# A change to a kernel

A Trainium2 kernel in Tile for eight cores. Each change is traced through the code before it is run; then its result is given, and at the end why.

## The inputs

From the reference program:

~~~python
kernel_name = 'mk_flamingo_gated_d1_seqx_r4_0f1a32'
~~~

The reference program's inputs, by name, type and shape, before any split over the cores:

~~~text
x: bfloat16 [2, 1024, 256]
ctx_1024: bfloat16 [2, 77, 256]
g_xattn: bfloat16 [1]
g_ffn: bfloat16 [1]
L0_xattn_Wq: bfloat16 [256, 256]
L0_xattn_bq: bfloat16 [256]
L0_xattn_Wk: bfloat16 [256, 256]
L0_xattn_bk: bfloat16 [256]
L0_xattn_Wv: bfloat16 [256, 256]
L0_xattn_bv: bfloat16 [256]
L0_xattn_Wo: bfloat16 [256, 256]
L0_xattn_bo: bfloat16 [256]
L0_ffn_w_gate: bfloat16 [704, 256]
L0_ffn_w_up: bfloat16 [704, 256]
L0_ffn_w_down: bfloat16 [256, 704]
~~~

## The kernel

This version passes the check below.

~~~python
import math
from contextlib import ExitStack
import concourse.bass as bass
import concourse.tile as tile
from concourse import mybir
F32 = mybir.dt.float32
BF = mybir.dt.bfloat16
F16 = mybir.dt.float16
U16 = mybir.dt.uint16
A = mybir.AluOpType
AF = mybir.ActivationFunctionType
AX = mybir.AxisListType
ET = mybir.EngineType
GROUPS = [list(range(8))]
RND = 1.5 * 2.0**32
QS = 2.0**14
def input_shard_spec():
    return {
        "x": ("core_a", ("core_b", "hbm"), None),
        "ctx_1024": ("core_a", None, None),
        "L0_ffn_w_gate": (("core_a", "core_b", "hbm"), None),
        "L0_ffn_w_up": (("core_a", "core_b", "hbm"), None),
        "L0_ffn_w_down": (("core_a", "core_b", "hbm"), None),
    }
def kernel(tc, ins, outs):
    nc = tc.nc
    v, s, g, t, sy = nc.vector, nc.scalar, nc.gpsimd, nc.tensor, nc.sync
    x = ins["x"][:, :, :].rearrange("o (t p) d -> p (o t) d", p=128)
    out = outs[0][:, :, :].flatten().rearrange("(r t p d) -> t p r d", t=2, p=128, d=256)
    lowp = nc.allow_low_precision(reason="bf16 quantization scales")
    GH = [list(range(0, 6)), list(range(6, 12)), list(range(12, 16))]
    GB = [0, 96, 160]
    with (
        tc.tile_pool(name="sb", bufs=1) as P,
        tc.tile_pool(name="w2", bufs=4) as P2,
        tc.tile_pool(name="ps", bufs=1, space=bass.MemoryType.PSUM) as PS,
        lowp,
    ):
        def mm(o, l, r, start=True, stop=True, **kw):
            t.matmul(o, lhsT=l, rhs=r, start=start, stop=stop, **kw)
        def mmx(o, l, r, start=False):
            mm(o, l, r, start=start, stop=True, skip_group_check=True)
        def T(shape, dt, name):
            return PS.tile(shape, dt, name=name, tag="T", bufs=3)
        def X(shape, dt, name):
            return PS.tile(shape, dt, name=name, tag="X1", bufs=1)
        def B(shape, dt, name):
            return psb[0].tile(shape, dt, name=name, tag="S", bufs=psb[1])
        psb_stack = ExitStack()
        psb = [psb_stack.enter_context(tc.tile_pool(name="psb", bufs=1, space=bass.MemoryType.PSUM)), 2]
        def split_banks():
            psb_stack.close()
            psb[:] = [psb_stack.enter_context(tc.tile_pool(name="psg", bufs=1, space=bass.MemoryType.PSUM)), 4]
        s.preload_act_table_set("natural_log_exp_and_others")
        stack = ExitStack()
        stack.enter_context(tc.manual_schedule(engines={ET.DVE, ET.Activation, ET.PE, ET.SP, ET.Pool}))
        def wload(eng, nm):
            w = P.tile([128, 2, 256], BF, name=nm)
            eng.dma_start(w[:], ins["L0_xattn_" + nm][:, :].rearrange("(k p) d -> p k d", p=128))
            return w
        rows = P.tile([128, 3, 256], BF, name="rows")
        def bload(eng, i, nm):
            eng.dma_start(rows[:, i, :], ins["L0_xattn_" + nm][:].unsqueeze(0).broadcast_to([128, 256]))
        xs = P.tile([128, 2, 256], BF, name="xs")
        ctx = P.tile([128, 256], BF, name="ctx")
        wgu = P.tile([128, 2, 256], BF, name="wgu")
        wd = P.tile([128, 352], BF, name="wd")
        wo = P.tile([128, 3, 256], BF, name="wo")
        woc = P.tile([128, 3, 256], BF, name="woc")
        wom = P.tile([128, 3], F32, name="wom")
        xc = P.tile([128, 2, 256], BF, name="xc")
        gl = P.tile([128, 2], BF, name="gl")
        sy.dma_start(xs[:], x)
        s.dma_start(ctx[:77, :], ins["ctx_1024"][:, :, :].rearrange("o p d -> p (o d)"))
        wk = wload(sy, "Wk")
        bload(sy, 0, "bk")
        wq = wload(sy, "Wq")
        bload(sy, 1, "bq")
        sy.dma_start(wgu[:88, 0, :], ins["L0_ffn_w_gate"][:, :])
        sy.dma_start(wgu[:88, 1, :], ins["L0_ffn_w_up"][:, :])
        wv = wload(sy, "Wv")
        for h in range(2):
            sy.dma_start(wd[32 * h : 32 * h + 32, :], ins["L0_ffn_w_down"][:, 352 * h : 352 * h + 352])
        sy.dma_start(wo[:, :2], ins["L0_xattn_Wo"][:, :].rearrange("(k p) d -> p k d", p=128))
        c128 = P.tile([128, 128], BF, name="c128")
        v.memset(c128[:], 1.0 / 128)
        kT = P.tile([128, 3, 77], BF, name="kT")
        v.memset(kT[96:128], 1.0)
        vaug = P.tile([128, 16, 17], BF, name="vaug")
        v.memset(vaug[:, :, 16:17], 1.0)
        v.memset(wd[64:128, :], 0.0)
        neg = P.tile([128, 2], F32, name="neg")
        v.memset(neg[:], -1.0)
        lnk = P.tile([128, 1], F32, name="lnk")
        v.memset(lnk[:], math.log(1e-12 * QS))
        eps = P.tile([128, 1], F32, name="eps")
        v.memset(eps[:], 1e-5)
        kfl = 1e-12 * QS
        half = P.tile([128, 2], F32, name="half")
        v.memset(half[:, 0:1], -0.5)
        v.memset(half[:, 1:2], 0.5)
        ident = P.tile([128, 128], BF, name="ident")
        g.memset(ident[:], 0.0)
        g.affine_select(out=ident[:], in_=ident[:], compare_op=A.not_equal, fill=1.0, base=0, pattern=[[-1, 128]], channel_multiplier=1)
        m6 = P.tile([128, 6, 1], BF, name="m6")
        g.memset(m6[:], 1.0)
        g.affine_select(out=m6[:96], in_=m6[:96], compare_op=A.is_ge, fill=0.0, base=0, pattern=[[-16, 6], [0, 1]], channel_multiplier=1)
        g.affine_select(out=m6[:96], in_=m6[:96], compare_op=A.is_ge, fill=0.0, base=15, pattern=[[16, 6], [0, 1]], channel_multiplier=-1)
        g.affine_select(out=m6[96:128], in_=m6[96:128], compare_op=A.is_equal, fill=0.0, base=0, pattern=[[-1, 6], [0, 1]], channel_multiplier=1)
        mxp = P.tile([128, 6, 128], BF, name="mxp")
        g.memset(mxp[:], 0.0)
        bload(g, 2, "bv")
        g.dma_start(gl[:, 0:1], ins["g_xattn"][:].unsqueeze(0).broadcast_to([128, 1]))
        g.dma_start(wo[:, 2, :], ins["L0_xattn_bo"][:].unsqueeze(0).broadcast_to([128, 256]))
        g.dma_start(gl[:, 1:2], ins["g_ffn"][:].unsqueeze(0).broadcast_to([128, 1]))
        mask = P.tile([128, 6, 77], BF, name="mask")
        s.copy(mask[:], m6[:].broadcast_to([128, 6, 77]))
        def warm(n):
            wm = B([128, 128], F32, "wm")
            for _ in range(n):
                mm(wm[:], c128[:], c128[:])
        def quant(src_red, src_j, np_, n, nb, guard, tag, parts=1, eng=None, trail=True):
            am = P2.tile([128, n, nb], F32, name="am_" + tag)
            v.tensor_reduce(am[:np_], src_red, axis=AX.X, op=A.max, apply_absolute_value=True)
            yield
            sc = P2.tile([128, n, nb], BF, name="sc_" + tag)
            v.tensor_scalar(sc[:np_], am[:np_], QS / 6.0, guard() if callable(guard) else guard, A.mult, A.max)
            yield
            iv = P2.tile([128, n, nb], BF, name="iv_" + tag)
            v.reciprocal(iv[:np_], sc[:np_])
            yield
            q = P2.tile([128, n, 16, nb], F16, name="q_" + tag)
            qi = P2.tile([128, n, 16, nb], F16, name="qi_" + tag)
            o = P2.tile([128, n, 16, nb], BF, name="o_" + tag)
            js = [slice(16 * i // parts, 16 * (i + 1) // parts) for i in range(parts)]
            bc = [np_, n, 16 // parts, nb]
            for j in js:
                (eng or v).tensor_tensor(q[:np_, :, j], src_j[:, :, j], iv[:np_].unsqueeze(2).broadcast_to(bc), A.mult)
            yield
            for j in js:
                v.tensor_scalar(qi[:np_, :, j].bitcast(U16), q[:np_, :, j].bitcast(U16), RND, -RND, A.add, A.add)
            yield
            for j in js:
                v.tensor_tensor(o[:np_, :, j], qi[:np_, :, j], sc[:np_].unsqueeze(2).broadcast_to(bc), A.mult)
            if trail:
                yield
            return o
        evg = P.tile([128, 8, 4, 88], BF, name="evg")
        evd = P.tile([128, 8, 4, 64], BF, name="evd")
        mg = P.tile([128, 4, 88], BF, name="mg")
        md = P.tile([128, 4, 64], BF, name="md")
        tg = P.tile([128, 2], F32, name="tg")
        def gu_quant():
            og = yield from quant(wgu[:88].rearrange("p u (b j) -> p u b j", j=16), wgu[:88].rearrange("p u (b j) -> p u j b", j=16), 88, 2, 16, 1e-12 * QS, "g", eng=g)
            yield
            pg = X([128, 4, 88], BF, "pg")
            ogf = og[:88].rearrange("p u j b -> p u (j b)")
            for u in range(2):
                for k in range(2):
                    t.transpose(pg[:, 2 * u + k, :], ogf[:, u, k * 128 : k * 128 + 128], ident[:88, :88])
            yield
            v.tensor_copy(mg[:], pg[:])
        def run(gen, n=99):
            for _ in range(n):
                if next(gen, 0) == 0:
                    return
        def both(a, b):
            la = lb = 1
            while la or lb:
                la = la and next(a, 0) != 0
                lb = lb and next(b, 0) != 0
        def both2(a, b, n):
            for _ in range(n):
                run(a, 1)
                run(b, 1)
        gq = gu_quant()
        mv1 = P.tile([128, 2, 2], F32, name="mv1")
        r1 = P.tile([128, 2, 1], F32, name="r1")
        ln1 = P.tile([128, 2, 1], F32, name="ln1")
        xn = P.tile([128, 2, 256], BF, name="xn")
        xnT = P.tile([128, 2, 256], BF, name="xnT")
        kmask = P.tile([128, 16, 77], BF, name="kmask")
        qT = P.tile([128, 3, 256], BF, name="qT")
        def ln1_act(tt):
            s.activation(ln1[:, tt], mv1[:, tt, 1:2], AF.Ln, bias=eps[:], scale=1.0)
            s.activation(r1[:, tt], ln1[:, tt], AF.Exp, scale=-0.5)
        def make_kmask(eng, gi):
            n, h0 = len(GH[gi]), GH[gi][0]
            eng.tensor_tensor(kmask[:, h0 : h0 + n], kT[:, gi, :].unsqueeze(1).broadcast_to([128, n, 77]), mask[:, 6 - n :], A.mult)
        def k_proj(g0, n, pk):
            for i in range(n):
                ms = slice(GB[g0 + i], GB[g0 + i] + 96)
                for k in range(2):
                    mm(pk[:96, i, :77], wk[:, k, ms], ctxT[:, k, :], start=(k == 0), stop=False)
                mm(pk[:96, i, :77], rows[:, 0, ms], c128[:, :77], start=False)
            s.copy(kT[:96, g0 : g0 + n], pk[:96, :n, :77])
        def x_tr(tt):
            px = T([128, 2, 128], BF, "px")
            for k in range(2):
                t.transpose(px[:, k, :], xn[:, tt, k * 128 : k * 128 + 128], ident[:])
            s.copy(xnT[:, :, tt * 128 : tt * 128 + 128], px[:])
        pqs = {}
        def q_evac(tt):
            s.copy(qT[:96, :, tt * 128 : tt * 128 + 128], pqs[tt][:96])
        def q_proj(tt, g0, n, pq, evac=True):
            ts_ = slice(tt * 128, tt * 128 + 128)
            for i in range(n):
                ms = slice(GB[g0 + i], GB[g0 + i] + 96)
                mm(pq[:96, i], rows[:, 1, ms], c128[:], start=True, stop=False)
                for k in range(2):
                    mm(pq[:96, i], wq[:, k, ms], xnT[:, k, ts_], start=False, stop=(k == 1))
            if evac:
                s.copy(qT[:96, g0 : g0 + n, ts_], pq[:96])
            pqs[tt] = pq
        for tt in range(2):
            st = P2.tile([128, 6], F32, name="st")
            v.bn_stats(st[:], xs[:, tt, :])
            v.bn_aggr(mv1[:, tt, :], st[:])
        warm(20)
        pt = T([128, 2, 128], BF, "pt")
        for k in range(2):
            t.transpose(pt[:, k, :77], ctx[:77, k * 128 : k * 128 + 128], ident[:77, :77])
        warm(6)
        ctxT = P.tile([128, 2, 77], BF, name="ctxT")
        s.copy(ctxT[:], pt[:, :, :77])
        for tt in range(2):
            ln1_act(tt)
            v.tensor_scalar(xc[:, tt, :], xs[:, tt, :], mv1[:, tt, 0:1], None, A.subtract)
            v.tensor_scalar(xn[:, tt, :], xs[:, tt, :], mv1[:, tt, 0:1], r1[:, tt, :], A.subtract, A.mult)
        k_proj(2, 1, T([128, 1, 78], F32, "pk"))
        make_kmask(g, 2)
        k_proj(0, 2, B([128, 2, 78], F32, "pk"))
        make_kmask(v, 0)
        make_kmask(g, 1)
        x_tr(0)
        x_tr(1)
        run(gq, 3)
        q_proj(0, 2, 1, T([128, 1, 128], F32, "pq"))
        q_proj(0, 0, 2, B([128, 2, 128], F32, "pq"))
        def d_quant():
            od = yield from quant(
                wd[:].rearrange("p (o b j) -> p o b j", o=1, j=16),
                wd[:].rearrange("p (o b j) -> p o j b", o=1, j=16), 128, 1, 22, 1e-12 * QS, "d", eng=g)
            yield
            pd = T([128, 4, 128], BF, "pd")
            odf = od[:].rearrange("p o j b -> p (o j b)")
            for k in range(4):
                t.transpose(pd[:88, k, :], odf[:, k * 88 : k * 88 + 88], ident[:])
            yield
            s.activation(md[:88], pd[:88, :, :64], AF.Copy, scale=tg[:88, 1:2])
        def gather(dst, src):
            with tc.collective(replica_groups=GROUPS, shared_outs=[dst], sems=1) as cc:
                n = cc.remote_dma_broadcast_einops(dst, src, remote_sem=cc.sems[0], repeat="R p k f -> S p R k f")
                cc.wait_inc(cc.sems[0], n, acquire=[dst])
        c128g = P.tile([128, 128], BF, name="c128g")
        x1s = []
        def tanh_g():
            eg = P.tile([128, 2], F32, name="eg")
            s.activation(eg[:], gl[:], AF.Exp, scale=2.0)
            ei = P.tile([128, 2], F32, name="ei")
            g.tensor_scalar(eg[:], eg[:], 1.0, 1.0, A.add, A.mult)
            g.tensor_tensor(ei[:], eg[:], neg[:], A.pow)
            g.tensor_scalar(tg[:], ei[:], -2.0, 1.0, A.mult, A.add)
            g.tensor_scalar(c128g[:], c128[:], tg[:, 0:1], 1.0, A.mult, A.mult)
        pvs = []
        def v_proj():
            pv = X([128, 256], F32, "pv")
            for k in range(2):
                mm(pv[:77, :], ctxT[:, k, :], wv[:, k, :], start=(k == 0), stop=False)
            yield
            mm(pv[:77, :], c128[:, :77], rows[:, 2, :], start=False)
            pvs.append(pv)
        def v_evac():
            s.copy(vaug[:77, :, :16], pvs[0][:77, :].rearrange("p (h d) -> p h d", h=16))
        def wo_mean(i):
            if i == 1:
                v.tensor_scalar(woc[:, i, :], wo[:, i, :], -1.0 / 256, 0.0, A.mult, A.add, accum_out=wom[:, i : i + 1])
            else:
                s.activation(woc[:, i, :], wo[:, i, :], AF.Copy, scale=-1.0 / 256, accum_out=wom[:, i : i + 1])
        def centre_wo():
            g.tensor_tensor(woc[:], wo[:], wom[:].unsqueeze(2).broadcast_to([128, 3, 256]), A.add)
        cs = {}
        def c_base(tt, pool):
            cs[tt] = pool([128, 256], F32, "c1" if tt else "c0")
            mmx(cs[tt][:], ident[:], xc[:, tt, :], start=True)
            mmx(cs[tt][:], c128g[:], woc[:, 2, :])
        def x1_all():
            x1 = X([128, 2, 256], F32, "x1")
            x1s.append(x1)
            mmx(x1[:], ident[:], xs[:], start=True)
            mmx(x1[:], c128g[:], wo[:, 2:3, :].broadcast_to([128, 2, 256]))
            yield
            for tt in range(2):
                for k in range(2):
                    mmx(x1[:, tt, :], oT[:, k, tt * 128 : tt * 128 + 128], wo[:, k, :])
        sms, pms, exs, avs, obs = {}, {}, {}, {}, {}
        units = [(0, 2), (0, 0), (0, 1), (1, 0), (1, 1), (1, 2)]
        def att_sm(u):
            tt, gi = units[u]
            ts_, n, h0 = slice(tt * 128, tt * 128 + 128), len(GH[gi]), GH[gi][0]
            sms[u] = T([128, n, 77], F32, "sm")
            mm(sms[u][:], qT[:96, gi, ts_], kmask[:96, h0 : h0 + n, :])
        def att_max(u):
            n = len(GH[units[u][1]])
            v.tensor_reduce(mxp[:, u, 102 - n : 102], sms[u][:], axis=AX.X, op=A.max, negate=True)
        def att_pm(u):
            tt, gi = units[u]
            pm = T([128, 128], BF, "pm")
            t.transpose(pm[:], mxp[:, u, :], ident[:])
            pms[u] = pm
        def att_cp(u):
            tt, gi = units[u]
            pm = pms[u]
            (s.copy if u < 2 else v.tensor_copy)(qT[96:128, gi, tt * 128 : tt * 128 + 128], pm[96:128, :])
        def att_ss(u):
            tt, gi = units[u]
            ts_, n, h0 = slice(tt * 128, tt * 128 + 128), len(GH[gi]), GH[gi][0]
            ss = B([128, 8, 128], F32, "ss")
            for i in range(n):
                mm(ss[:77, i, :], kmask[:, h0 + i, :], qT[:, gi, ts_])
            ex = P2.tile([128, 6, 128], BF, name="ex")
            s.activation(ex[:77, :n], ss[:77, :n], AF.Exp, scale=0.25)
            exs[u] = ex
        def att_c(u):
            tt, gi = units[u]
            n, h0 = len(GH[gi]), GH[gi][0]
            if u % 3 == 0:
                avs[tt] = T([128, 16, 17], F32, "av")
            for i in range(n):
                mm(avs[tt][:, h0 + i, :], exs[u][:77, i, :], vaug[:77, h0 + i, :])
        oT = P.tile([128, 2, 256], BF, name="oT")
        def att_o(tt):
            av = avs[tt]
            rs = P2.tile([128, 16, 1], F32, name="rs")
            v.reciprocal(rs[:], av[:, :, 16:17])
            yield
            ob = P2.tile([128, 16, 16], BF, name="ob")
            v.scalar_tensor_tensor(ob[:], av[:, :, :16], tg[:, 0:1], rs[:].broadcast_to([128, 16, 16]), A.mult, A.mult)
            obs[tt] = ob
            yield
        def att_x(tt):
            ts_ = slice(tt * 128, tt * 128 + 128)
            po = T([128, 2, 128], BF, "po")
            obf = obs[tt][:].rearrange("p h d -> p (h d)")
            for k in range(2):
                t.transpose(po[:, k, :], obf[:, k * 128 : k * 128 + 128], ident[:])
            yield
            v.tensor_copy(oT[:, :, ts_], po[:])
            yield
            for k in range(2):
                mmx(cs[tt][:], oT[:, k, ts_], woc[:, k, :])
        eout = P.tile([128, 2, 8, 256], BF, name="eout")
        rrs, xqTs, hbs, hTs, hts = {}, {}, {}, {}, {}
        junk = P.tile([128, 256], BF, name="junk")
        def var2(tt):
            ssq = P2.tile([128, 1], F32, name="ssq")
            s.activation(junk[:], cs[tt][:], AF.Square, accum_out=ssq[:])
            rr = P2.tile([128, 2], F32, name="rr")
            if tt == 0:
                lv = P2.tile([128, 1], F32, name="lv")
                s.activation(lv[:], ssq[:], AF.Ln, bias=eps[:], scale=1.0 / 256)
                s.activation(rr[:, 1:2], lv[:], AF.Exp, bias=lnk[:], scale=0.5)
                s.activation(rr[:, 0:1], lv[:], AF.Exp, scale=-0.5)
            else:
                w = P2.tile([128, 1], F32, name="w")
                g.tensor_scalar(w[:], ssq[:], kfl * kfl / 256, kfl * kfl * 1e-5, A.mult, A.add)
                g.tensor_tensor(rr[:, 1:2], w[:], half[:, 1:2], A.pow)
                g.tensor_tensor(rr[:, 0:1], w[:], half[:, 0:1], A.pow)
                g.tensor_scalar(rr[:, 0:1], rr[:, 0:1], kfl, 1.0, A.mult, A.mult)
            rrs[tt] = rr
        def x_quant(tt):
            xq = yield from quant(
                cs[tt][:].rearrange("p (o b j) -> p o b j", o=1, j=16),
                cs[tt][:].rearrange("p (o b j) -> p o j b", o=1, j=16), 128, 1, 16, lambda: rrs[tt][:, 1:2], "x")
            yield
            pxq = T([128, 2, 128], BF, "pxq")
            xqf = xq[:].rearrange("p o j b -> p (o j b)")
            for k in range(2):
                t.transpose(pxq[:, k, :], xqf[:, k * 128 : k * 128 + 128], ident[:])
            yield
            xqT = P2.tile([128, 2, 128], BF, name="xqT")
            s.copy(xqT[:], pxq[:])
            xqTs[tt] = xqT
        def gate_up(tt, cp):
            gs = []
            for u in range(2):
                gu = B([128, 512], F32, "gu")
                gs.append(gu)
                for k in range(2):
                    mm(gu[:, :352], xqTs[tt][:, k, :], evg[:, 4 * cp : 4 * cp + 4, 2 * u + k, :], start=(k == 0), stop=(k == 1))
            yield
            sg = P2.tile([128, 16, 22], BF, name="sg")
            s.activation(sg[:], gs[0][:, :352].rearrange("p (b j) -> p j b", j=16), AF.Silu, scale=rrs[tt][:, 0:1])
            yield
            up = P2.tile([128, 16, 22], BF, name="up")
            s.activation(up[:], gs[1][:, :352].rearrange("p (b j) -> p j b", j=16), AF.Copy, scale=rrs[tt][:, 0:1])
            hbs[tt, cp] = (sg, up)
        def h_chain(tt, cp):
            sg, up = hbs[tt, cp]
            last = (tt, cp) == (1, 1)
            hb = P2.tile([128, 1, 16, 22], BF, name="hb")
            v.tensor_tensor(hb[:, 0], up[:], sg[:], A.mult)
            yield
            o = yield from quant(hb[:].rearrange("p c j b -> p c b j"), hb[:], 128, 1, 22, 1e-12 * QS, "h", 2 if last else 1, trail=False)
            of = o[:].rearrange("p c j b -> p (c j b)")
            hT = P2.tile([128, 4, 128], BF, name="hT")
            hTs[tt, cp] = hT
            for e in range(2 if tt else 1):
                ks = range(2 * e, 2 * e + 2) if tt else range(4)
                ph = (B if tt else T)([128, len(ks), 128], BF, "ph")
                for i, k in enumerate(ks):
                    t.transpose(ph[:88, i, :], of[:, k * 88 : k * 88 + 88], ident[:])
                (v.tensor_copy if last and e else s.copy)(hT[:88, ks[0] : ks[-1] + 1], ph[:88])
            yield
        def down(tt, cp):
            for jq in range(4):
                mmx(x1s[0][:, tt, :], hTs[tt, cp][:88, jq], evd[:88, :, jq, 32 * cp : 32 * cp + 32])
        def tail_halves(tt):
            ot = P2.tile([128, 256], BF, name="ot")
            s.copy(ot[:], x1s[0][:, tt])
            with tc.collective(replica_groups=GROUPS, shared_outs=[eout[:, tt]], sems=2) as cc:
                n = []
                for e in range(2):
                    ps = slice(64 * e, 64 * e + 64)
                    n.append(cc.remote_dma_broadcast_einops(eout[ps, tt], ot[ps], remote_sem=cc.sems[e], repeat="R p f -> S p R f"))
                for e in range(2):
                    ps = slice(64 * e, 64 * e + 64)
                    cc.wait_inc(cc.sems[e], n[e], acquire=[eout[ps, tt]])
                    sy.dma_start(out[tt][ps], eout[ps, tt])
        dq = d_quant()
        vp, o0, o1, a0, a1 = v_proj(), att_o(0), att_o(1), att_x(0), att_x(1)
        att_sm(0)
        att_sm(1)
        q_proj(1, 0, 3, B([128, 3, 128], F32, "pq"), False)
        run(gq, 1)
        tanh_g()
        wo_mean(2)
        wo_mean(0)
        att_max(0)
        att_pm(0)
        att_cp(0)
        q_evac(1)
        att_sm(2)
        att_max(1)
        run(vp)
        att_pm(1)
        att_cp(1)
        att_ss(0)
        v_evac()
        att_max(2)
        att_sm(3)
        wo_mean(1)
        centre_wo()
        run(gq, 1)
        att_pm(2)
        att_cp(2)
        att_ss(1)
        att_sm(4)
        att_ss(2)
        att_max(3)
        att_pm(3)
        run(gq, 1)
        att_cp(3)
        att_ss(3)
        att_max(4)
        att_sm(5)
        run(gq, 2)
        att_c(0)
        att_c(1)
        att_pm(4)
        att_cp(4)
        att_max(5)
        att_c(2)
        att_ss(4)
        run(o0, 1)
        att_pm(5)
        att_cp(5)
        run(o0)
        run(gq)
        gather(evg[:], mg[:])
        att_ss(5)
        run(a0, 1)
        att_c(3)
        c_base(0, X)
        run(a0, 1)
        run(dq, 3)
        att_c(4)
        run(a0)
        var2(0)
        att_c(5)
        q0, q1 = x_quant(0), x_quant(1)
        split_banks()
        s.preload_act_table_set("silu_and_others")
        c_base(1, T)
        warm(8)
        run(dq, 1)
        run(o1, 1)
        run(q0, 1)
        run(o1)
        run(q0, 2)
        run(a1, 1)
        warm(4)
        run(a1, 1)
        run(a1)
        var2(1)
        run(q0, 2)
        warm(8)
        run(q0, 2)
        run(q1, 1)
        run(q0)
        run(dq, 2)
        run(q1, 1)
        xa = x1_all()
        run(xa, 1)
        g00, g01, g10, g11 = (gate_up(tt, cp) for tt in range(2) for cp in range(2))
        run(g00)
        run(g01, 1)
        run(q1, 3)
        hc = {"A": h_chain(0, 0)}
        run(hc["A"], 1)
        run(q1, 2)
        run(dq, 2)
        run(xa)
        run(g01)
        run(q1)
        run(dq)
        gather(evd[:88], md[:88])
        run(g10)
        run(g11)
        for n, tt, cp in (("B", 0, 1), ("C", 1, 0), ("D", 1, 1)):
            hc[n] = h_chain(tt, cp)
        for n in "ABABABABABAB":
            run(hc[n], 1)
        for n in "CB":
            run(hc[n], 1)
        down(0, 0)
        down(0, 1)
        tail_halves(0)
        warm(14)
        for n in "CDCCDCDCDCDDD":
            run(hc[n], 1)
        down(1, 0)
        down(1, 1)
        tail_halves(1)
        stack.close()
        psb_stack.close()
~~~

## The check

Each version is built for the chip and then run in the instruction-level simulator with its race detector on. The run must end, and the outputs must be finite and agree with the reference within bounds. A version can fail by a data race, a semaphore race, a deadlock, NaN or inf, wrong values, a read of memory that it has not written, or a refusal by the build. The simulator fills memory that was never written with NaN and refuses most reads of bytes that still belong to an earlier tile. Tile gives a tile its slot at its first write; tiles of one tag take their slots in the order in which the code first writes them, while other ready work may be reordered; a deadlock over slots is found when the kernel is built.

## Change 1, to the kernel above

~~~diff
--- before.py
+++ after.py
@@ -132,23 +132,24 @@
             q = P2.tile([128, n, 16, nb], F16, name="q_" + tag)
             qi = P2.tile([128, n, 16, nb], F16, name="qi_" + tag)
             o = P2.tile([128, n, 16, nb], BF, name="o_" + tag)
-            js = [slice(16 * i // parts, 16 * (i + 1) // parts) for i in range(parts)]
-            bc = [np_, n, 16 // parts, nb]
+            js = [slice(0, 16)] if parts == 1 else [slice(0, 12), slice(12, 16)]
             for j in js:
-                (eng or v).tensor_tensor(q[:np_, :, j], src_j[:, :, j], iv[:np_].unsqueeze(2).broadcast_to(bc), A.mult)
+                (eng or v).tensor_tensor(q[:np_, :, j], src_j[:, :, j], iv[:np_].unsqueeze(2).broadcast_to([np_, n, j.stop - j.start, nb]), A.mult)
             yield
             for j in js:
                 v.tensor_scalar(qi[:np_, :, j].bitcast(U16), q[:np_, :, j].bitcast(U16), RND, -RND, A.add, A.add)
             yield
             for j in js:
-                v.tensor_tensor(o[:np_, :, j], qi[:np_, :, j], sc[:np_].unsqueeze(2).broadcast_to(bc), A.mult)
+                v.tensor_tensor(o[:np_, :, j], qi[:np_, :, j], sc[:np_].unsqueeze(2).broadcast_to([np_, n, j.stop - j.start, nb]), A.mult)
             if trail:
                 yield
             return o
         evg = P.tile([128, 8, 4, 88], BF, name="evg")
-        evd = P.tile([128, 8, 4, 64], BF, name="evd")
+        evd = P.tile([128, 8, 3, 64], BF, name="evd")
+        CH = [slice(0, 128), slice(128, 256), slice(256, 352)]
         mg = P.tile([128, 4, 88], BF, name="mg")
-        md = P.tile([128, 4, 64], BF, name="md")
+        md = P.tile([128, 3, 64], BF, name="md")
+        g.memset(md[96:128, 2], 0.0)
         tg = P.tile([128, 2], F32, name="tg")
         def gu_quant():
             og = yield from quant(wgu[:88].rearrange("p u (b j) -> p u b j", j=16), wgu[:88].rearrange("p u (b j) -> p u j b", j=16), 88, 2, 16, 1e-12 * QS, "g", eng=g)
@@ -242,12 +243,13 @@
                 wd[:].rearrange("p (o b j) -> p o b j", o=1, j=16),
                 wd[:].rearrange("p (o b j) -> p o j b", o=1, j=16), 128, 1, 22, 1e-12 * QS, "d", eng=g)
             yield
-            pd = T([128, 4, 128], BF, "pd")
-            odf = od[:].rearrange("p o j b -> p (o j b)")
-            for k in range(4):
-                t.transpose(pd[:88, k, :], odf[:, k * 88 : k * 88 + 88], ident[:])
-            yield
-            s.activation(md[:88], pd[:88, :, :64], AF.Copy, scale=tg[:88, 1:2])
+            pd = T([128, 3, 64], BF, "pd")
+            odf = od[:64].rearrange("p o j b -> p (o j b)")
+            for k, c in enumerate(CH):
+                t.transpose(pd[: c.stop - c.start, k, :], odf[:, c], ident[:64, :64])
+            yield
+            s.activation(md[:, :2], pd[:, :2], AF.Copy, scale=tg[:, 1:2])
+            s.activation(md[:96, 2], pd[:96, 2], AF.Copy, scale=tg[:96, 1:2])
         def gather(dst, src):
             with tc.collective(replica_groups=GROUPS, shared_outs=[dst], sems=1) as cc:
                 n = cc.remote_dma_broadcast_einops(dst, src, remote_sem=cc.sems[0], repeat="R p k f -> S p R k f")
@@ -403,18 +405,20 @@
             yield
             o = yield from quant(hb[:].rearrange("p c j b -> p c b j"), hb[:], 128, 1, 22, 1e-12 * QS, "h", 2 if last else 1, trail=False)
             of = o[:].rearrange("p c j b -> p (c j b)")
-            hT = P2.tile([128, 4, 128], BF, name="hT")
+            hT = P2.tile([128, 3, 128], BF, name="hT")
             hTs[tt, cp] = hT
-            for e in range(2 if tt else 1):
-                ks = range(2 * e, 2 * e + 2) if tt else range(4)
-                ph = (B if tt else T)([128, len(ks), 128], BF, "ph")
-                for i, k in enumerate(ks):
-                    t.transpose(ph[:88, i, :], of[:, k * 88 : k * 88 + 88], ident[:])
-                (v.tensor_copy if last and e else s.copy)(hT[:88, ks[0] : ks[-1] + 1], ph[:88])
+            for k0, k1 in ((0, 2), (2, 3)) if tt else ((0, 3),):
+                ph = (B if tt else T)([128, k1 - k0, 128], BF, "ph")
+                for k in range(k0, k1):
+                    n = CH[k].stop - CH[k].start
+                    t.transpose(ph[:n, k - k0, :], of[:, CH[k]], ident[:])
+                n = 96 if k0 else 128
+                (v.tensor_copy if last and k0 else s.copy)(hT[:n, k0:k1], ph[:n])
             yield
         def down(tt, cp):
-            for jq in range(4):
-                mmx(x1s[0][:, tt, :], hTs[tt, cp][:88, jq], evd[:88, :, jq, 32 * cp : 32 * cp + 32])
+            for k, c in enumerate(CH):
+                n = c.stop - c.start
+                mmx(x1s[0][:, tt, :], hTs[tt, cp][:n, k], evd[:n, :, k, 32 * cp : 32 * cp + 32])
         def tail_halves(tt):
             ot = P2.tile([128, 256], BF, name="ot")
             s.copy(ot[:], x1s[0][:, tt])
@@ -459,31 +463,31 @@
         att_ss(2)
         att_max(3)
         att_pm(3)
+        att_c(0)
         run(gq, 1)
+        run(gq, 2)
+        att_c(1)
         att_cp(3)
         att_ss(3)
         att_max(4)
         att_sm(5)
-        run(gq, 2)
-        att_c(0)
-        att_c(1)
         att_pm(4)
         att_cp(4)
+        att_c(2)
         att_max(5)
-        att_c(2)
         att_ss(4)
         run(o0, 1)
         att_pm(5)
+        run(o0)
         att_cp(5)
-        run(o0)
         run(gq)
         gather(evg[:], mg[:])
+        run(a0, 1)
         att_ss(5)
-        run(a0, 1)
         att_c(3)
         c_base(0, X)
         run(a0, 1)
-        run(dq, 3)
+        run(dq, 1)
         att_c(4)
         run(a0)
         var2(0)
@@ -493,11 +497,13 @@
         s.preload_act_table_set("silu_and_others")
         c_base(1, T)
         warm(8)
-        run(dq, 1)
         run(o1, 1)
         run(q0, 1)
         run(o1)
-        run(q0, 2)
+        run(q0, 1)
+        run(dq, 1)
+        run(q0, 1)
+        run(dq, 2)
         run(a1, 1)
         warm(4)
         run(a1, 1)
@@ -524,7 +530,7 @@
         run(g01)
         run(q1)
         run(dq)
-        gather(evd[:88], md[:88])
+        gather(evd[:], md[:])
         run(g10)
         run(g11)
         for n, tt, cp in (("B", 0, 1), ("C", 1, 0), ("D", 1, 1)):
~~~

### Trace

1. Hunks in order.
 - `quant`: `js` becomes 0:12 and 12:16 when `parts` is 2; broadcast shapes follow each slice.
 - `evd` becomes [128,8,3,64], `md` [128,3,64]; `CH` = 128, 128, 96 columns; Pool zeroes `md[96:128, 2]`.
 - `d_quant`: `pd` (tag T) becomes [128,3,64], filled by three transposes of 64 partitions; two ACT copies go into `md`.
 - `h_chain`: `hT` [128,3,128]; `ph` (tag T for tt 0, tag S for tt 1) in chunk groups (0,3), or (0,2) and (2,3).
 - `down`: three matmuls with K = 128, 128, 96.
 - Schedule: `att_c(0..2)`, `run(gq,2)`, `run(o0)`, `run(a0,1)` and the `dq`/`q0` steps move.
 - `gather(evd[:], md[:])` sends all 128 partitions.

2. `quant` slices. With `parts=1` there is one slice 0:16 and the broadcast is [np_, n, 16, nb] as before. With `parts=2` (chain D) the slices hold 12 and 4 rows of j, and `j.stop - j.start` gives 12 and 4. In flat (j b) order with b = 22, the first part ends at 264, so chunks 0 and 1 (0:256) lie in it and chunk 2 (256:352) needs both. In code order all 16 rows are written before the transposes. This closes on the two slices summing to 16.

3. Do the hidden indices of `hT` and `evd` still agree? `of` and `odf` both flatten (j b) of a 16 by 22 block, and both are cut by `CH`. Chunk k, row r is index 128k + r on each side, and 128+128+96 = 352. `down` pairs `hT[:n, k]` with `evd[:n, :, k, 32cp:32cp+32]`, giving 8·32 = 256 columns, the width of `x1s[0][:, tt, :]`. The layout agrees.

4. `d_quant` shapes. Input `odf[:, c]` is [64, 128] or [64, 96], identity [64,64], output [128,64] or [96,64]. Each output row is 64 bf16 = 128 bytes, even and word-aligned, so the paired 2-byte words that the Trainium skill's PSUM page describes for transposes land in place. The readers are `pd[:, :2]`, rows 0–127 of chunks 0 and 1, all written, and `pd[:96, 2]`, exactly the 96 rows written. `scale=tg[:96, 1:2]` is a per-partition operand written by Pool in `tanh_g`. No unwritten byte is touched here.

5. Does `gather(evd[:], md[:])` send unwritten rows? Chunks 0 and 1 have 128 rows from ACT; chunk 2 has 96 from ACT and 96–127 from `g.memset(md[96:128, 2], 0.0)`. Every byte has a writer. The einops pattern has the same form as the `evg` gather, with R = 8, k = 3, f = 64.

6. Generator counts. `dq` steps: am, sc, iv, q, qi, o, an empty one, transposes, ACT copies. Before: 3+1, then 2, 2, rest. After: 1+1+2 = 4, then the same 2, 2, rest. `q0` takes 1+1+1 = 3 before `a1`, formerly 1+2. `gq` reaches step 8 by 3+1+1+1+2. Step 8 takes the X1 slot of `pv`, whose last reader `v_evac()` comes earlier. Totals match.

7. Tag T with three slots under the moved `att_c(0)`. First writes now run sm3, pm2, sm4, pm3, av0, sm5, pm4, pm5, po, av1. At pm3, sm3 was drained by `att_max(3)` and pm2 by `att_cp(2)`; pm3 and av0 take those two, with sm4 in the third. Then `att_cp(3)` frees pm3 and `att_max(4)` frees sm4 before sm5 and pm4. `att_cp(4)` frees a slot for pm5, and av0 is drained by `run(o0)` before po. Each request follows the release it needs in code order, so there is no cycle.

8. Do the moved reads have their writers? `att_c(0)` needs `exs[0]` (from `att_ss(0)`) and `vaug` (from `v_evac`), both earlier. `att_c(1)` and `att_c(2)` follow `att_ss(1)` and `att_ss(2)`. `run(a0,1)` uses `obs[0]`, set by `run(o0)` above it. `att_ss(5)` still follows `att_cp(5)`. These close.

9. `h_chain` for tt = 1. Group (0,2): n = 128 and both transposes fill 128 rows of `ph`; the copy reads `ph[:128]`. Group (2,3): `k0` = 2, so n = 96; the transpose writes `ph[:96, 0, :]` and the copy reads `ph[:96]`. Reads equal writes.

10. `h_chain` for tt = 0. The only group is (0,3), with `ph` = T([128,3,128], BF). k=0 writes `ph[:128, 0]`, k=1 `ph[:128, 1]`, k=2 has n = 96 and writes `ph[:96, 2]`. Then `n = 96 if k0 else 128` with `k0` = 0 gives 128, and the copy is `s.copy(hT[:128, 0:3], ph[:128])`. It reads `ph[96:128, 2, :]`, 32 partitions by bytes 512–767 of the bank. Does anything fill them? A transpose of a [128,96] slice outputs 96 partitions. The Trainium skill's PSUM page says the inactive partitions of a written quadrant keep their data, and here 96–127 is a separate quadrant altogether. No memset touches `ph`.

11. What lies in those bytes? Tag T slots earlier held tiles such as `sm` ([128,6,77] fp32, 1848 bytes), so the region belongs to an earlier tile, or was never written under this one. `down` uses only `hT[:96, 2]`, so the stray values would not reach the output, yet the read itself happens in chains A and B on every schedule.

12. `down` reads `hT[:n, k]` and `evd[:n]`, all written. The remaining tail is unchanged in shape.

13. Weighing. Only step 10 fails, and it is certain: chain A's ACT copy reads 32 partitions of chunk 2 that no transpose of this tile wrote. The simulator should refuse it as stale bytes of an earlier tile. NaN is a lesser alternative, and a pass would need the read to go unchecked.

Verdict before the run: it reads memory that it has not written, or goes out of bounds (chance of passing: 5 in 100).

### Result

The version read memory that it had not written, or went out of bounds.

~~~text
concourse.bass_interp.WorkerFailure: Worker process crashed during simulation: 1 (exit code 1), 2 (exit code 1), 3 (exit code 1), 4 (exit code 1), 5 (exit code 1), 6 (exit code 1), 7 (exit code 1), 8 (exit code 1)
Worker 1 raised RuntimeError: Attempt to read data for psum tensor ph_638 (id: 52) accessed memory that's potentially conflicting with
- c1_466 (line 44, id: 35)
(The other workers' errors are in this exception's `raised`, and on stderr.)
~~~

## Trying a fix

Step 10 found this fault. `ph_638` is the tag T `ph` with `k0` = 0, whose copy reads `ph[:128]` although chunk 2 ends at row 96. `c1_466`, 1024 bytes per partition, held the slot earlier and still owns those bytes. Chunk 2 needs a 96-row copy.

~~~diff
--- before.py
+++ after.py
@@ -413,6 +413,8 @@
                     n = CH[k].stop - CH[k].start
                     t.transpose(ph[:n, k - k0, :], of[:, CH[k]], ident[:])
-                n = 96 if k0 else 128
-                (v.tensor_copy if last and k0 else s.copy)(hT[:n, k0:k1], ph[:n])
+                if k0 == 0:
+                    s.copy(hT[:, :2], ph[:, :2])
+                if k1 == 3:
+                    (v.tensor_copy if last else s.copy)(hT[:96, 2:3], ph[:96, 2 - k0 :])
             yield
         def down(tt, cp):
~~~

Chunks 0 and 1 are copied over 128 written rows and chunk 2 over 96, for both values of `tt`. `down` reads exactly those parts of `hT`. Chains A and B gain one ACT copy each; slots, tile sizes and generator counts stay the same. The remaining risk is a later fault in `down` or the wider `evd` gather, neither of which shows one by reading. Chance of passing: 90 in 100.

The patched version passed the check.

The pass confirms that the 128-row copy of chunk 2 was the refused read, and that the longer layout, the moved schedule and the wider `evd` gather hold in the simulator; the patched version was not run on a chip. The patch cures the fault for the check. It gives up only the single joint copy: chains A and B take two ACT copies each. No other place needs mending.

## Why change 1 failed

The rule comes from the check: most reads of bytes that still belong to an earlier tile are refused, whether or not the value read is used later. Before the change every chunk had 88 rows and the joint copy read `ph[:88]`, so written and read rows agreed for any grouping.

By the code, a chip (not run) would likely compute the right output: the stray rows land in `hT[96:128, 2]`, and `down` reads `hT[:n, k]` with `n` = 96 there.

On a chip. Only the checker objects to this; by the code and the pages no harm to the result on a chip follows (not run).

The trace in hindsight. The forecast was right, and step 10 decided it. Step 11 left open whether the bytes were an earlier tile's or never written, and offered `sm` as an example holder; the message names another tile of tag T. In ACT's order the ACT copies of step 9 come after the refused read, and chain D's VectorE copy needs transposes that PE runs after `down(0, 0)`, which reads chain A's `hT`, so the failing run does not test that step; the patched version keeps the lines of steps 4 and 5 and the same row counts as in step 9, and it passes.

To carry over. When equal chunks become unequal and several share one PSUM tile, compare the partitions that each transpose writes with those that the joint copy reads, for every grouping the loop can take.
